# Gated delta-rule attention followed by a soft mixture-of-experts layer

A Trainium2 kernel in raw Bass, and a series of changes to it. Each change is traced through the code, then its result is given.

`attention` walks 16 chunks of 128 tokens for two groups of two batches. It normalises `x`, projects it, builds a masked triangular inverse by doubling and carries the state `R[g]` from chunk to chunk, storing `x1_dram`, `X_dram` and `XT_dram`. `moe` then walks four batches: it keeps the logits in `L`, forms shifted exponentials `E` in two passes of 512 slots, and feeds TensorE with fp16 high and low parts such as `Eh`/`El` and `hh`/`hl`. SP and the other queues move data, TensorE writes PSUM, and ScalarE, VectorE and Pool share the elementwise work. Most hand-overs are a semaphore raised on completion and awaited at a count built from the loop index, often with one initial increment as a credit; the attention semaphores are cleared before `moe` begins.

## The inputs

The reference program's inputs, by name, type and shape:

~~~text
L0_attn_x: float32 [4, 2048, 256]
L0_attn_Wq: float32 [256, 128]
L0_attn_bq: float32 [128]
L0_attn_Wk: float32 [256, 128]
L0_attn_bk: float32 [128]
L0_attn_Wv: float32 [256, 128]
L0_attn_bv: float32 [128]
L0_attn_Wa: float32 [256, 1]
L0_attn_ba: float32 [1]
L0_attn_Wb: float32 [256, 1]
L0_attn_bb: float32 [1]
L0_attn_Wg: float32 [256, 128]
L0_attn_bg: float32 [128]
L0_attn_Wo: float32 [128, 256]
L0_attn_bo: float32 [256]
L0_ffn_gamma_x: float32 [256]
L0_ffn_gamma_slot: float32 [256]
L0_ffn_slot_embeds: float32 [8, 128, 256]
L0_ffn_w1: float32 [256, 1024]
L0_ffn_w2: float32 [1024, 256]
~~~

## The kernel

This version passes the check below. Parts that the changes do not touch are left out, as marked.

~~~python
import math
from contextlib import ExitStack
import concourse.bass as bass
import numpy as np
from concourse import mybir
F32 = mybir.dt.float32
F16 = mybir.dt.float16
ALU = mybir.AluOpType
ACT = mybir.ActivationFunctionType
AX = mybir.AxisListType
P = 128
B = 4
T = 2048
D = 256
C = 128
KD = D // P
NCH = T // P
NG = 2
GB = B // NG
NL = 7
KVW = 2 * C + 2
LN_EPS = 1e-5
RMS_GUARD = 1e-24 / D
NORM_EPS2 = 1e-24
C_ID, C_MASK = 0, P
CONSTW = P * (1 + NL)
def constants():
    s, t = np.arange(P)[:, None], np.arange(P)[None, :]
    parts = [np.eye(P)]
    for l in range(NL):
        h = 1 << l
        m = (s // (2 * h) == t // (2 * h)) & (s // h % 2 == 0) & (t // h % 2 == 1)
        parts.append(m * (-1.0 if l == 0 else 1.0))
    return np.concatenate([np.asarray(p, np.float32) for p in parts], axis=1)
def attention(nc, io, x1_dram, X_dram, XT_dram):
    held = []
    with ExitStack() as ctx:
        def sb(name, shape, dt=F32):
            return ctx.enter_context(nc.sbuf_tensor(name, shape, dt))
        def per_group(name, shape, dt=F32):
            return [sb(f"{name}{g}", shape, dt) for g in range(NG)]
        def sem(name):
            held.append(ctx.enter_context(nc.semaphore("a_" + name)))
            return held[-1]
        def sems(name):
            return [sem(f"{name}{g}") for g in range(NG)]
        const = sb("a_const", [P, CONSTW])
        ident = const[:, C_ID:C_ID + P]
        ident16 = sb("a_ident16", [P, P], F16)
        wkv = sb("wkv", [P, KD, KVW])
        wqg = sb("wqg", [P, KD, 2 * C])
        wo = sb("wo", [P, D])
        bkv = sb("bkv", [P, KVW])
        bq = sb("bq", [P, 1])
        bg = sb("bg", [P, 1])
        bo = sb("bo", [P, D])
        neg_half = sb("a_neg_half", [P, GB])
        ln_eps = sb("a_ln_eps", [P, GB])
        zeros = sb("a_zeros", [P, P])
        x = per_group("x", [P, GB, D])
        xres = per_group("xres", [P, GB, D])
        stats = per_group("stats", [P, GB, 6])
        mv = per_group("mv", [P, GB, 2])
        rstd = per_group("rstd", [P, GB])
        xn = per_group("xn", [P, GB, D])
        xnT = per_group("xnT", [P, KD, GB, P])
        kvab = per_group("kvab", [P, GB, KVW])
        qT = per_group("qT", [P, GB, P])
        qTg = per_group("qTg", [P, GB, P])
# ... lines 70 to 80 left out
        M = per_group("M", [P, GB, P])
        moff = per_group("moff", [P, NL, GB, P])
        Z = per_group("Z", [P, GB, P])
        ZT = per_group("ZT", [P, GB, P])
        P1T = per_group("P1T", [P, GB, P])
        X0 = per_group("X0", [P, GB, C])
        S = per_group("S", [P, GB, C])
        R = per_group("R", [P, GB, C])
        U = per_group("U", [P, GB, C])
        UT = per_group("UT", [P, GB, P])
        PT = per_group("PT", [P, GB, P])
        OT = per_group("OT", [P, GB, P])
# ... lines 93 to 101 left out
        XT = per_group("XT", [P, 2, KD, GB, P], F16)
        bank = [[ctx.enter_context(nc.psum_tensor(f"a_bank{g}{n}", [P, 512], F32)) for n in range(4)]
                for g in range(NG)]
        def half(g, n, h=0):
            return bank[g][n][:, h * GB * P:(h + 1) * GB * P].rearrange("p (b t) -> p b t", b=GB)
# ... lines 107 to 111 left out
         U_ps, U_ok, R_ps, R_ok, UT_ps, UT_ok, sc_ps, PT_ok, OT_ps, OT_ok, y_ps, x1_ok, x1_out, stats2_ok, mv2_ok, guard_ok, var2_ok, rvar_ok, xf_ok, Xh_ok, Xl_ok, XT_ps, XT_ok,
         X_out) = [
            sems(n) for n in (
                "x_in x_read xres_ok stats_ok mv_ok rstd_a rstd_ok xn_ok xnT_ps xnT_ok kv_ps kv_ok qg_ps "
                "qg_ok ab_ok kn_ok krn_a krn_ok kh_ok abc_ps kT_ps kT_ok gam_ok gbc_ok scaled_ok khd_ok "
                "kk_ps M_ok z_half moff_ok ZT_ps ZT_ok P1T_ps P1T_ok Z_ps Z_ok kr_ps X0_ok S_ok "
                "U_ps U_ok R_ps R_ok UT_ps UT_ok sc_ps PT_ok OT_ps OT_ok y_ps x1_ok x1_out "
                "stats2_ok mv2_ok guard_ok var2_ok rvar_ok xf_ok Xh_ok Xl_ok XT_ps XT_ok X_out").split()]
        N_CONSTS = 13 * 16
        work = ExitStack()
        block = work.enter_context(nc.Block())
        @block.sync
        def _(sp):
            def bcast(v, n):
                return v.rearrange("(a n) -> a n", a=1).broadcast_to([P, n])
            for dst, src in (
                (const[:, :], io["const"]),
                (wkv[:, :, 0:C], io["L0_attn_Wk"].rearrange("(k p) n -> p k n", p=P)),
                (wkv[:, :, C:2 * C], io["L0_attn_Wv"].rearrange("(k p) n -> p k n", p=P)),
                (wkv[:, :, 2 * C:2 * C + 1], io["L0_attn_Wa"].rearrange("(k p) n -> p k n", p=P)),
                (wkv[:, :, 2 * C + 1:], io["L0_attn_Wb"].rearrange("(k p) n -> p k n", p=P)),
                (wqg[:, :, 0:C], io["L0_attn_Wq"].rearrange("(k p) n -> p k n", p=P)),
                (wqg[:, :, C:], io["L0_attn_Wg"].rearrange("(k p) n -> p k n", p=P)),
                (wo[:, :], io["L0_attn_Wo"]),
                (bkv[:, 0:C], bcast(io["L0_attn_bk"], C)),
                (bkv[:, C:2 * C], bcast(io["L0_attn_bv"], C)),
                (bkv[:, 2 * C:2 * C + 1], bcast(io["L0_attn_ba"], 1)),
                (bkv[:, 2 * C + 1:], bcast(io["L0_attn_bb"], 1)),
                (bo[:, :], bcast(io["L0_attn_bo"], D)),
            ):
                sp.dma_start(dst, src, allow_slow_non_contiguous=True).then_inc(consts_in, 16)
            def load(i, n):
                for g in range(NG):
                    sp.wait_ge(xn_ok[g], n)
                    sp.wait_ge(xres_ok[g], n)
                    sp.dma_start(x[g][:, :, :], io["L0_attn_x"][g * GB:(g + 1) * GB, bass.ds(i * P, P), :]
                                 .rearrange("b p d -> p b d")).then_inc(x_in[g], 16)
            def store_parts(i, n):
                for g in range(NG):
                    gb = slice(g * GB, (g + 1) * GB)
                    sp.wait_ge(Xh_ok[g], n)
                    sp.dma_start(X_dram[0, gb, bass.ds(i * P, P), :].rearrange("b p d -> p b d"),
                                 Xh[g][:, :, :]).then_inc(X_out[g], 16)
                    sp.wait_ge(Xl_ok[g], n)
                    sp.dma_start(X_dram[1, gb, bass.ds(i * P, P), :].rearrange("b p d -> p b d"),
                                 Xl[g][:, :, :]).then_inc(X_out[g], 16)
                    sp.wait_ge(consts_in, N_CONSTS)
                    sp.wait_ge(XT_ok[g], n)
                    sp.dma_start(XT_dram[:, :, gb, bass.ds(i * P, P)],
                                 XT[g][:, :, :, :, :].rearrange("p s k b t -> p (s k) b t")).then_inc(X_out[g], 16)
            load(0, 1)
            with sp.Fori(0, NCH - 1) as i:
                n = sp.snap(i + 1)
                load(n, i + 2)
                store_parts(i, n)
            store_parts(NCH - 1, NCH)
        @block.gpsimd
        def _(pool):
            pool.dma_start(bq[:, :], io["L0_attn_bq"].rearrange("(p n) -> p n", n=1),
                           allow_slow_non_contiguous=True).then_inc(cols_in, 16)
            pool.dma_start(bg[:, :], io["L0_attn_bg"].rearrange("(p n) -> p n", n=1),
                           allow_slow_non_contiguous=True).then_inc(cols_in, 16)
            pool.memset(ln_eps[:, :], LN_EPS)
            pool.memset(neg_half[:, :], -0.5).then_inc(pool_consts, 1)
            pool.wait_ge(pool_consts, 1)
            pool.wait_ge(consts_in, N_CONSTS)
            for g in range(NG):
                pool.sem_inc(xres_ok[g], 1)
            with pool.Fori(0, NCH) as i:
                n = pool.snap(i + 1)
                for g in range(NG):
                    pool.wait_ge(mv_ok[g], n)
                    pool.tensor_tensor(rstd[g][:, :], mv[g][:, :, 1], ln_eps[:, :], ALU.add).then_inc(rstd_a[g], 1)
                    pool.wait_ge(rstd_a[g], n)
                    pool.tensor_tensor(rstd[g][:, :], rstd[g][:, :], neg_half[:, :], ALU.pow).then_inc(rstd_ok[g], 1)
                for g in range(NG):
                    pool.wait_ge(x_in[g], 16 * n)
                    pool.wait_ge(x1_ok[g], n)
                    pool.tensor_tensor(xres[g][:, :, :], x[g][:, :, :],
                                       bo[:, :].rearrange("p (a d) -> p a d", a=1).broadcast_to([P, GB, D]),
                                       ALU.add).then_inc(xres_ok[g], 1)
                for g in range(NG):
                    pool.wait_ge(pool_consts, 1)
                    pool.wait_ge(kn_ok[g], n)
                    pool.tensor_scalar(krn[g][:, :], kn2[g][:, :], NORM_EPS2, None, ALU.max).then_inc(krn_a[g], 1)
                    pool.wait_ge(krn_a[g], n)
                    pool.tensor_tensor(krn[g][:, :], krn[g][:, :], neg_half[:, :], ALU.pow).then_inc(krn_ok[g], 1)
                for g in range(NG):
                    pool.wait_ge(gbc_ok[g], n)
                    pool.wait_ge(kT_ok[g], n)
                    pool.tensor_tensor(kTg[g][:, :, :], kT[g][:, :, :], gbc[g][:, :, :], ALU.mult)
                    pool.wait_ge(qg_ok[g], n)
                    pool.tensor_tensor(qTg[g][:, :, :], qT[g][:, :, :], gbc[g][:, :, :], ALU.mult)\
                        .then_inc(scaled_ok[g], 1)
                for g in range(NG):
                    pool.wait_ge(M_ok[g], n)
                    m0 = const[:, C_MASK:C_MASK + P].rearrange("p (a t) -> p a t", a=1).broadcast_to([P, GB, P])
                    pool.tensor_tensor(moff[g][:, 0], M[g][:, :, :], m0, ALU.mult).then_inc(z_half[g], 1)
                    pool.wait_ge(z_half[g], n)
                    pool.tensor_tensor(Z[g][:, :, :], moff[g][:, 0],
                                       ident.rearrange("p (a t) -> p a t", a=1).broadcast_to([P, GB, P]),
                                       ALU.add).then_inc(moff_ok[g], 1)
                for l in range(1, NL):
                    for g in range(NG):
                        ml = const[:, C_MASK + l * P:C_MASK + (l + 1) * P]
                        pool.tensor_tensor(moff[g][:, l], M[g][:, :, :],
                                           ml.rearrange("p (a t) -> p a t", a=1).broadcast_to([P, GB, P]),
                                           ALU.mult).then_inc(moff_ok[g], 1)
                for g in range(NG):
                    pool.wait_ge(var2_ok[g], n)
                    pool.tensor_tensor(rvar[g][:, :], var2[g][:, :], neg_half[:, :], ALU.pow).then_inc(rvar_ok[g], 1)
        @block.vector
        def _(dve):
            dve.wait_ge(consts_in, N_CONSTS)
            dve.tensor_copy(ident16[:, :], ident)
            dve.memset(zeros[:, :], 0.0).then_inc(dve_consts, 1)
            for g in range(NG):
                dve.memset(R[g][:, :, :], 0.0).then_inc(R_ok[g], 1)
            for g in range(NG):
                dve.sem_inc(xn_ok[g], 1)
                dve.sem_inc(x1_ok[g], 1)
            dve.wait_ge(dve_consts, 1)
            dve.wait_ge(consts_in, N_CONSTS)
            with dve.Fori(0, NCH) as i:
                n = dve.snap(i + 1)
                for g in range(NG):
                    dve.wait_ge(x_in[g], 16 * n)
                    for b in range(GB):
                        last = dve.bn_stats(stats[g][:, b, :], x[g][:, b, :])
                    last.then_inc(stats_ok[g], 1)
                    dve.wait_ge(dve_consts, 1)
                    dve.wait_ge(stats_ok[g], n)
                    for b in range(GB):
                        last = dve.bn_aggr(mv[g][:, b, :], stats[g][:, b, :])
                    last.then_inc(mv_ok[g], 1)
                for g in range(NG):
                    dve.wait_ge(rstd_ok[g], n)
                    for b in range(GB):
                        last = dve.tensor_scalar(xn[g][:, b, :], x[g][:, b, :], mv[g][:, b, 0:1],
                                                 rstd[g][:, b:b + 1], ALU.subtract, ALU.mult)
                    last.then_inc(xn_ok[g], 1)
                for g in range(NG):
                    dve.wait_ge(kv_ps[g], n)
# ... lines 255 to 294 left out
                for g in range(NG):
                    dve.wait_ge(R_ps[g], n)
                    dve.wait_ge(gbc_ok[g], n)
                    for b in range(GB):
                        last = dve.scalar_tensor_tensor(R[g][:, b, :], R[g][:, b, :], gbc[g][:, b, P - 1:P],
                                                        half(g, 0)[:, b, :], ALU.mult, ALU.add)
                    last.then_inc(R_ok[g], 1)
                for g in range(NG):
                    dve.wait_ge(sc_ps[g], n)
# ... lines 304 to 308 left out
                for g in range(NG):
# ... lines 310 to 312 left out
                    dve.tensor_tensor(x1[g][:, :, :], xres[g][:, :, :],
                                      bank[g][1][:, :].rearrange("p (b d) -> p b d", b=GB), ALU.add)\
                        .then_inc(x1_ok[g], 1)
                for g in range(NG):
                    dve.wait_ge(x1_ok[g], n + 1)
                    for b in range(GB):
                        last = dve.bn_stats(stats2[g][:, b, :], x1[g][:, b, :])
                    last.then_inc(stats2_ok[g], 1)
                    dve.wait_ge(dve_consts, 1)
                    dve.wait_ge(stats2_ok[g], n)
                    for b in range(GB):
# ... lines 324 to 338 left out
                    dve.wait_ge(X_out[g], 48 * n)
                    dve.tensor_tensor(Xl[g][:, :, :], xf[g][:, :, :], Xh[g][:, :, :], ALU.subtract)\
                        .then_inc(Xl_ok[g], 1)
        @block.scalar
        def _(act):
            act.wait_ge(cols_in, 32)
            for g in range(NG):
                act.sem_inc(x1_out[g], 16)
                act.sem_inc(X_out[g], 48)
            with act.Fori(0, NCH) as i:
                n = act.snap(i + 1)
                for g in range(NG):
                    act.wait_ge(xnT_ps[g], n)
                    act.copy(xnT[g][:, :, :, :].rearrange("p k b t -> p (k b t)"), bank[g][0][:, :])\
                        .then_inc(xnT_ok[g], 1)
                for g in range(NG):
                    act.wait_ge(kv_ok[g], n)
                    for b in range(GB):
                        last = act.activation(junk[g][:, b, :], kvab[g][:, b, 0:C], ACT.Square,
                                              accum_out=kn2[g][:, b:b + 1])
                    last.then_inc(kn_ok[g], 1)
                    act.activation(ab[g][:, :, :], kvab[g][:, :, 2 * C:], ACT.Sigmoid).then_inc(ab_ok[g], 1)
                for g in range(NG):
                    act.wait_ge(qg_ps[g], n)
                    act.activation(qT[g][:, :, :], half(g, 3, 0), ACT.Identity, bias=bq[:, 0:1])
                    act.activation(gateT[g][:, :, :], half(g, 3, 1), ACT.Sigmoid, bias=bg[:, 0:1])\
                        .then_inc(qg_ok[g], 1)
                for g in range(NG):
                    act.wait_ge(kT_ps[g], n)
                    act.copy(kT[g][:, :, :], half(g, 1)).then_inc(kT_ok[g], 1)
                for l in range(1, NL):
                    for g in range(NG):
                        act.wait_ge(ZT_ps[g], (NL - 1) * i + l)
                        act.copy(ZT[g][:, :, :], half(g, 3)).then_inc(ZT_ok[g], 1)
                    for g in range(NG):
                        act.wait_ge(P1T_ps[g], (NL - 1) * i + l)
                        act.copy(P1T[g][:, :, :], half(g, 0)).then_inc(P1T_ok[g], 1)
                for g in range(NG):
                    act.wait_ge(U_ps[g], n)
                    for b in range(GB):
                        last = act.activation(U[g][:, b, :], half(g, 3)[:, b, :], ACT.Identity,
                                              scale=ab[g][:, b, 1:2])
                    last.then_inc(U_ok[g], 1)
                for g in range(NG):
                    act.wait_ge(UT_ps[g], n)
                    act.copy(UT[g][:, :, :], half(g, 1)).then_inc(UT_ok[g], 1)
                for g in range(NG):
                    act.wait_ge(x1_ok[g], n + 1)
                    act.dma_start(x1_dram[g * GB:(g + 1) * GB, bass.ds(i * P, P), :].rearrange("b p d -> p b d"),
                                  x1[g][:, :, :]).then_inc(x1_out[g], 16)
                for g in range(NG):
                    act.wait_ge(xf_ok[g], n)
                    act.wait_ge(X_out[g], 48 * n)
                    act.copy(Xh[g][:, :, :], xf[g][:, :, :]).then_inc(Xh_ok[g], 1)
                for g in range(NG):
                    act.wait_ge(XT_ps[g], n)
                    act.copy(XT[g][:, :, :, :, :].rearrange("p s k b t -> p (s k b t)"),
                             bank[g][2][:, :].bitcast(F16)).then_inc(XT_ok[g], 1)
            for g in range(NG):
                act.wait_ge(x1_out[g], 16 * NCH + 16)
                act.wait_ge(X_out[g], 16 * 3 * NCH + 48)
        @block.tensor
        def _(pe):
            pe.wait_ge(consts_in, N_CONSTS)
            pe.wait_ge(dve_consts, 1)
            with pe.Fori(0, NCH) as i:
                n = pe.snap(i + 1)
                for g in range(NG):
                    pe.wait_ge(xn_ok[g], n + 1)
                    pe.wait_ge(R_ok[g], n)
                    for k in range(KD):
                        for b in range(GB):
# ... lines 411 to 511 left out
                    pe.wait_ge(Xl_ok[g], n)
                    bank16 = bank[g][2][:, :].bitcast(F16)
                    for s, part in enumerate((Xh, Xl)):
                        for k in range(KD):
                            for b in range(GB):
                                at = ((s * KD + k) * GB + b) * P
                                last = pe.transpose(bank16[:, at:at + P], part[g][:, b, k * P:(k + 1) * P],
                                                    ident16[:, :])
                    last.then_inc(XT_ps[g], 1)
        work.close()
        with nc.Block() as clearing:
            @clearing.gpsimd
            def _(pool):
                for s in held:
                    pool.sem_clear(s)
E_SLOTS = 1024
HID = 4 * D
NS = E_SLOTS // P
NT = T // P
HS = E_SLOTS // 2
QS = HS // P
NF = HID // P
XW = D + 1
XS = D + 2
WSCALE = 64.0
ESHIFT = 12 * math.log(2)
def moe(nc, io, x1_dram, X_dram, XT_dram, out):
    with ExitStack() as ctx:
        def sb(name, shape, dt=F32):
            return ctx.enter_context(nc.sbuf_tensor("m_" + name, shape, dt))
        def two(name, shape, dt=F32):
            return [sb(f"{name}{p}", shape, dt) for p in range(2)]
        def sem(name):
            return ctx.enter_context(nc.semaphore("m_" + name))
        def sems(name):
            return [sem(f"{name}{p}") for p in range(2)]
# ... lines 548 to 550 left out
        L = sb("L", [P, NT, E_SLOTS])
        X = sb("X", [P, 2, NT, XS], F16)
        XT = sb("XT", [P, 2 * KD, T], F16)
        seT = sb("seT", [P, 2, KD, E_SLOTS], F16)
        w1s = sb("w1s", [P, 2, KD, HID], F16)
        w2s = sb("w2s", [P, 2, NF, D], F16)
        gx = sb("gx", [P, D])
        gs = sb("gs", [P, D])
        gx_col = sb("gx_col", [P, KD])
        neg_half = sb("neg_half", [P, NS])
        slots_in = L[:, 0:2, :].rearrange("p a n -> p (a n)").rearrange("p (e d) -> p e d", d=D)
        w1_in = L[:, 2:4, :].rearrange("p a n -> p (a n)").rearrange("p (k n) -> p k n", k=KD)
        w2_in = L[:, 4:6, :].rearrange("p a n -> p (a n)").rearrange("p (f n) -> p f n", f=NF)
        slots_n = L[:, 6:8, :].rearrange("p a n -> p (a n)").rearrange("p (e d) -> p e d", d=D)
        slots_g = L[:, 8:10, :].rearrange("p a n -> p (a n)").rearrange("p (e d) -> p e d", d=D)
        w1_g = L[:, 10:12, :].rearrange("p a n -> p (a n)").rearrange("p (k n) -> p k n", k=KD)
        junk = L[:, 12:14, :].rearrange("p a n -> p (a n)").rearrange("p (e d) -> p e d", d=D)
        gxs = sb("gxs", [P, D])
        sp_h = L[:, 14, :].bitcast(F16).rearrange("p (e d) -> p e d", d=D)
        sp_l = L[:, 15, :].bitcast(F16).rearrange("p (e d) -> p e d", d=D)
# ... lines 571 to 580 left out
        E = two("E", [P, HS])
# ... lines 582 to 598 left out
        wide = [ctx.enter_context(nc.psum_tensor(f"m_wide{n}", [P, 1024], F32)) for n in range(4)]
# ... lines 600 to 616 left out
        N_IN = 7 * 16
        HB = NT // 2
# ... lines 619 to 621 left out
        def _(sp):
            def bcast(v, n):
                return v.rearrange("(a n) -> a n", a=1).broadcast_to([P, n])
            for dst, src in (
                (ident[:, :], io["const"][:, C_ID:C_ID + P]),
                (slots_in, io["L0_ffn_slot_embeds"].rearrange("e p d -> p e d")),
                (w1_in, io["L0_ffn_w1"].rearrange("(k p) n -> p k n", p=P)),
                (w2_in, io["L0_ffn_w2"].rearrange("(f p) n -> p f n", p=P)),
                (gx[:, :], bcast(io["L0_ffn_gamma_x"], D)),
                (gs[:, :], bcast(io["L0_ffn_gamma_slot"], D)),
                (gx_col[:, :], io["L0_ffn_gamma_x"].rearrange("(k p) -> p k", p=P)),
            ):
                sp.dma_start(dst, src, allow_slow_non_contiguous=True).then_inc(in_ok, 16)
            for p in range(2):
                sp.sem_inc(o_out[p], 16)
            with sp.Fori(0, B) as b:
                nb = sp.snap(b + 1)
                sp.wait_ge(cT_ps, nb)
                sp.dma_start(XT[:, :, :], XT_dram[:, :, b, :]).then_inc(XT_in, 16)
                done = sp.snap(sp.to_reg(2 * b + 1))
                sp.wait_ge(in_ok, N_IN)
                sp.wait_ge(acc_ps, done)
                with sp.Fori(0, NT) as j:
                    for s in range(2):
                        sp.dma_start(X[:, s, bass.ds(j, 1), 0:D].rearrange("q a d -> q (a d)"),
                                     X_dram[s, b, bass.ds(j * P, P), :]).then_inc(X_in, 16)
                with sp.Fori(0, HB) as h:
                    n = sp.snap(b * HB + h + 1)
                    for p in range(2):
                        sp.wait_ge(o_ok[p], n)
                        sp.dma_start(x1t[p][:, :], x1_dram[b, bass.ds(h * 2 * P + p * P, P), :])\
                            .then_inc(x1_in[p], 16)
                    for p in range(2):
                        sp.wait_ge(o_ok[p], n + 1)
                        sp.dma_start(out[b, bass.ds(h * 2 * P + p * P, P), :], o[p][:, :]).then_inc(o_out[p], 16)
            for p in range(2):
                sp.wait_ge(o_out[p], 16 * B * HB + 16)
        @block.gpsimd
        def _(pool):
            pool.memset(neg_half[:, :], -0.5)
            pool.memset(zero16[:, :], 0.0)
            for s in range(2):
                pool.memset(X[:, s, :, D:], 1.0 - s)
            pool.memset(Ph[:, :, D:], WSCALE)
            pool.memset(Pl[:, :, D:], 0.0).then_inc(pc, 1)
            pool.wait_ge(pc, 1)
            pool.wait_ge(sq_ok, 1)
            pool.tensor_scalar(sn2g[:, :], sn2[:, :], NORM_EPS2, None, ALU.max).then_inc(sn_g, 1)
            pool.wait_ge(sn_g, 1)
            pool.tensor_tensor(srn[:, :], sn2g[:, :], neg_half[:, :], ALU.pow).then_inc(srn_ok, 1)
            with pool.Fori(0, 2 * B) as s:
                with pool.Fori(0, HB) as h:
                    for p in range(2):
                        n = pool.snap(pool.to_reg(s * HB + h + 1))
                        pool.wait_ge(pc, 1)
                        pool.wait_ge(E_ok[p], n)
                        pool.wait_ge(B_ps[p], n)
                        pool.tensor_copy(Eh[p][:, :], E[p][:, :]).then_inc(Eh_ok[p], 1)
                for f in range(NF):
                    n = pool.snap(pool.to_reg(s * (NF // 2) + f // 2 + 1))
                    pool.wait_ge(pc, 1)
                    pool.wait_ge(hf_ok[f % 2], n)
                    pool.tensor_copy(hh[:, f, :], hf[f % 2][:, :]).then_inc(hh_ok[f % 2], 1)
        @block.vector
        def _(dve):
            dve.wait_ge(in_ok, N_IN)
            dve.tensor_copy(ident16[:, :], ident[:, :])
            dve.tensor_tensor(gxs[:, :], gx[:, :], gs[:, :], ALU.mult).then_inc(gxs_ok, 1)
            dve.wait_ge(srn_ok, 1)
            for e in range(NS):
                last = dve.tensor_scalar(slots_n[:, e, :], slots_in[:, e, :], srn[:, e:e + 1], math.sqrt(D),
                                         ALU.mult, ALU.mult)
# ... lines 694 to 720 left out
            with dve.Fori(0, B) as b:
                nb = dve.snap(b + 1)
                dve.memset(cmax[:, :], -3.0e38).then_inc(cm_ok, 1)
                with dve.Fori(0, HB) as h:
                    m = dve.snap(b * HB + h)
                    for p in range(2):
                        dve.wait_ge(L_ok[p], m + 2)
                        dve.wait_ge(cm_ok, 2 * m + nb + p)
                        dve.tensor_tensor(cmax[:, :], cmax[:, :], L[:, bass.ds(2 * h + p, 1), :]
                                          .rearrange("q a n -> q (a n)"), ALU.max).then_inc(cm_ok, 1)
                        dve.tensor_reduce(rmax[:, bass.ds(2 * h + p, 1)], L[:, bass.ds(2 * h + p, 1), :]
                                          .rearrange("q a n -> q (a n)"), AX.X, ALU.max, negate=True)\
                            .then_inc(rm_ok, 1)
                dve.wait_ge(rm_ok, NT * nb)
                dve.tensor_scalar(nrm[:, :], rmax[:, :], ESHIFT, None, ALU.add).then_inc(A_dve, 1)
                dve.wait_ge(cT_ps, nb + 1)
                dve.tensor_reduce(mcol[:, :], wide[2][:, :].rearrange("q (e t) -> q e t", t=P), AX.X, ALU.max)\
                    .then_inc(mc_ok, 1)
                dve.wait_ge(mc_ok, nb)
                dve.tensor_scalar(mcs[:, :], mcol[:, :], ESHIFT, None, ALU.subtract).then_inc(mcs_ok, 1)
                with dve.Fori(0, 2) as v:
                    s = dve.snap(2 * b + v)
                    def shifted(h, p):
                        dve.wait_ge(El_ok[p], s * HB + h + 1)
                        dve.tensor_tensor(Dm[p][:, :],
                                          L[:, bass.ds(2 * h + p, 1), bass.ds(v * HS, HS)]
                                          .rearrange("q a n -> q (a n)"),
                                          Mb[:, bass.ds(v * HS, HS)], ALU.subtract).then_inc(D_ok[p], 1)
                    def low(h, p):
                        n = s * HB + h + 1
                        dve.wait_ge(Eh_ok[p], n)
                        dve.tensor_tensor(El[p][:, :], E[p][:, :], Eh[p][:, :], ALU.subtract).then_inc(El_ok[p], 1)
# ... lines 753 to 773 left out
                    for f in range(NF):
                        dve.wait_ge(hh_ok[f % 2], s * (NF // 2) + f // 2 + 1)
                        dve.tensor_tensor(hl[:, f, :], hf[f % 2][:, :], hh[:, f, :], ALU.subtract)\
                            .then_inc(hl_ok[f % 2], 1)
# ... lines 778 to 783 left out
                def low_weights(h, p):
                    n = b * HB + h + 1
                    dve.wait_ge(Th_ok[p], n)
                    dve.tensor_tensor(Tl[p][:, :], tp[p][:, :], Th[p][:, :], ALU.subtract).then_inc(Tl_ok[p], 1)
                def finish(h, p):
                    n = b * HB + h + 1
                    dve.wait_ge(co_ps[p], n)
                    dve.reciprocal(cden[p][:, :], co[p][:, D:D + 1]).then_inc(cd_ok[p], 1)
                    dve.wait_ge(cd_ok[p], n)
                    dve.wait_ge(x1_in[p], 16 * n)
                    dve.wait_ge(o_out[p], 16 * n)
                    dve.scalar_tensor_tensor(o[p][:, :], co[p][:, 0:D], cden[p][:, 0:1], x1t[p][:, :],
                                             ALU.mult, ALU.add).then_inc(o_ok[p], 1)
# ... lines 797 to 806 left out
        def _(act):
            act.wait_ge(in_ok, N_IN)
            for e in range(NS):
                last = act.activation(junk[:, e, :], slots_in[:, e, :], ACT.Square, accum_out=sn2[:, e:e + 1])
# ... lines 811 to 819 left out
            with act.Fori(0, B) as b:
                nb = act.snap(b + 1)
                with act.Fori(0, HB) as h:
                    m = act.snap(b * HB + h + 1)
                    for p in range(2):
                        act.wait_ge(pc, 1)
                        act.wait_ge(lg_ps[p], m)
                        act.copy(L[:, bass.ds(2 * h + p, 1), :].rearrange("q a n -> q (a n)"), lg[p][:, :])\
                            .then_inc(L_ok[p], 1)
                act.wait_ge(Mb_ps, nb)
                act.copy(Mb[:, :], wide[3][:, :]).then_inc(Mb_ok, 1)
                with act.Fori(0, 2) as v:
                    s = act.snap(2 * b + v)
                    with act.Fori(0, HB) as h:
                        for p in range(2):
                            act.wait_ge(D_ok[p], s * HB + h + 1)
                            act.activation(E[p][:, :], Dm[p][:, :], ACT.Exp).then_inc(E_ok[p], 1)
                    act.wait_ge(sT_ps, s + 1)
                    act.copy(sTh[:, :, :].rearrange("q k n -> q (k n)"), wide[2][:, :]).then_inc(sTh_ok, 1)
                    for f in range(NF):
                        n = s * (NF // 2) + f // 2 + 1
                        act.wait_ge(up_ps[f % 2], n)
                        act.wait_ge(hl_ok[f % 2], n)
                        act.activation(hf[f % 2][:, :], up[f % 2], ACT.Gelu, scale=1.0 / WSCALE)\
                            .then_inc(hf_ok[f % 2], 1)
                    for q in range(QS):
                        act.wait_ge(pc, 1)
                        act.wait_ge(dn_ps[q % 2], s * (QS // 2) + q // 2 + 1)
                        act.copy(Ph[:, bass.ds(v * QS + q, 1), 0:D].rearrange("q a n -> q (a n)"), down[q % 2])\
                            .then_inc(Ph_ok[q % 2], 1)
                def weights(h, p):
                    n = act.snap(b * HB + h + 1)
                    act.wait_ge(pc, 1)
                    act.wait_ge(tp_ps[p], n)
                    act.activation(Ec[p][:, :], L[:, bass.ds(2 * h + p, 1), :].rearrange("q a n -> q (a n)"),
                                   ACT.Exp, bias=nrm[:, bass.ds(2 * h + p, 1)]).then_inc(Ec_ok[p], 1)
                def high(h, p):
                    n = b * HB + h + 1
                    act.wait_ge(tp_ps[p], n + 1)
                    act.copy(Th[p][:, :], tp[p][:, :]).then_inc(Th_ok[p], 1)
                act.wait_ge(A_dve, nb)
                weights(0, 0)
                with act.Fori(0, HB - 1) as h:
                    weights(h, 1)
                    high(h, 0)
                    weights(h + 1, 0)
                    high(h, 1)
                weights(HB - 1, 1)
                high(HB - 1, 0)
                high(HB - 1, 1)
        @block.tensor
        def _(pe):
            pe.wait_ge(pc, 1)
            pe.wait_ge(sll_ok, 1)
            for e in range(NS):
# ... lines 875 to 883 left out
            pe.wait_ge(set_up, 1)
            for p in range(2):
                pe.sem_inc(B_ps[p], 1)
                pe.sem_inc(tp_ps[p], 1)
            pe.sem_inc(cT_ps, 1)
            pe.sem_inc(acc_ps, 1)
            with pe.Fori(0, B) as b:
                nb = pe.snap(b + 1)
                pe.wait_ge(XT_in, 16 * nb)
                turned = pe.snap(pe.to_reg(HB * b + 1))
                pe.wait_ge(pc, 1)
                for p in range(2):
                    pe.wait_ge(Tl_ok[p], turned)
                with pe.Fori(0, HB) as h:
                    m = pe.snap(b * HB + h + 1)
                    for p in range(2):
                        pe.wait_ge(L_ok[p], m)
                        for j in range(2):
                            c = 0
                            for k in range(KD):
                                for sx, ss in parts3:
                                    last = pe.matmul(lg[p][:, j * 512:(j + 1) * 512],
# ... lines 906 to 909 left out
                        last.then_inc(lg_ps[p], 1)
                pe.wait_ge(cm_ok, (NT + 1) * nb)
                for p in range(2):
                    pe.wait_ge(o_ok[p], HB * b + 1)
                for e in range(NS):
                    last = pe.transpose(wide[2][:, e * P:(e + 1) * P], cmax[:, e * P:(e + 1) * P], ident[:, :])
                last.then_inc(cT_ps, 1)
                pe.wait_ge(mcs_ok, nb)
                for e in range(NS):
                    last = pe.transpose(wide[3][:, e * P:(e + 1) * P], mcs[:, e:e + 1].broadcast_to([P, P]),
                                        ident[:, :])
                last.then_inc(Mb_ps, 1)
                arrived = pe.snap(pe.to_reg(32 * NT * nb))
                pe.wait_ge(pc, 1)
                pe.wait_ge(X_in, arrived)
                with pe.Fori(0, 2) as v:
                    s = pe.snap(2 * b + v)
                    pe.wait_ge(sl_ok, s + 1)
                    for p in range(2):
                        pe.wait_ge(L_ok[p], HB * nb + 1)
                    for q in range(QS):
                        pe.matmul(acc[q], zero16[:, 0:P], zero16[:, :], start=True, stop=False)
                    with pe.Fori(0, HB) as h:
                        for p in range(2):
# ... lines 934 to 936 left out
                            for q in range(QS):
                                qs = slice(q * P, (q + 1) * P)
                                for e, sx in ((Eh, 0), (Eh, 1), (El, 0)):
                                    last = pe.matmul(acc[q], e[p][:, qs],
                                                     X[:, sx, bass.ds(j, 1), 0:XW].rearrange("q a n -> q (a n)"),
                                                     start=False, stop=False)
                            last.then_inc(B_ps[p], 1)
                    for q in range(QS):
                        last = pe.matmul(acc[q], zero16[:, 0:P], zero16[:, :], start=False, stop=True)
                    last.then_inc(acc_ps, 1)
                    pe.wait_ge(sl_ok, s + 2)
                    pe.wait_ge(Pl_ok[1], s * (QS // 2) + 1)
# ... lines 949 to 955 left out
                    for f in range(NF):
                        if f >= 2:
                            pe.wait_ge(hf_ok[f % 2], s * (NF // 2) + f // 2)
                        c = 0
                        for k in range(KD):
# ... lines 961 to 965 left out
                    for p in range(2):
                        pe.wait_ge(hl_ok[p], (s + 1) * (NF // 2) + 1)
                    hT = (hh, hl)
                    for q in range(QS):
# ... lines 970 to 978 left out
                def turn(h, p):
                    n = b * HB + h + 1
                    pe.wait_ge(Ec_ok[p], n)
                    pe.wait_ge(Tl_ok[p], n)
                    for e in range(NS):
                        last = pe.transpose(tp[p][:, e * P:(e + 1) * P], Ec[p][:, e * P:(e + 1) * P], ident[:, :])
                    last.then_inc(tp_ps[p], 1)
                def combine(h, p):
                    n = b * HB + h + 1
                    pe.wait_ge(Tl_ok[p], n + 1)
                    pe.wait_ge(o_ok[p], n)
                    c = 0
                    for e in range(NS):
                        es = slice(e * P, (e + 1) * P)
                        for a, pp in ((Th, Ph), (Th, Pl), (Tl, Ph)):
                            last = pe.matmul(co[p], a[p][:, es], pp[:, e, 0:XW], start=(c == 0),
                                             stop=(c == 3 * NS - 1))
                            c += 1
                    last.then_inc(co_ps[p], 1)
# ... lines 998 to 1008 left out
def build(nc, io, out):
    with ExitStack() as ctx:
        x1_dram = nc.dram_tensor("x1_dram", (B, T, D), F32, kind="Internal").ap()
        X_dram = nc.dram_tensor("X_dram", (2, B, T, D), F16, kind="Internal").ap()
        XT_dram = nc.dram_tensor("XT_dram", (P, 2 * KD, B, T), F16, kind="Internal").ap()
        attention(nc, io, x1_dram, X_dram, XT_dram)
        moe(nc, io, x1_dram, X_dram, XT_dram, out)
_INS = ["L0_attn_x", "L0_attn_Wq", "L0_attn_bq", "L0_attn_Wk", "L0_attn_bk", "L0_attn_Wv", "L0_attn_bv",
        "L0_attn_Wa", "L0_attn_ba", "L0_attn_Wb", "L0_attn_bb", "L0_attn_Wg", "L0_attn_bg", "L0_attn_Wo",
        "L0_attn_bo", "L0_ffn_gamma_x", "L0_ffn_gamma_slot", "L0_ffn_slot_embeds", "L0_ffn_w1", "L0_ffn_w2"]
def kernel(**inputs):
# ... lines 1020 to 1025 left out
    for name in _INS + ["const"]:
        a = _np.ascontiguousarray(constants() if name == "const" else inputs[name])
        arrays[f"in_{name}_dram"] = a
        io[name] = nc.dram_tensor(f"in_{name}_dram", a.shape, _mybir.dt.from_np(a.dtype), kind="ExternalInput").ap()
    out = nc.dram_tensor("out_0_dram", (B, T, D), F32, kind="ExternalOutput").ap()
# ... lines 1031 to 1034 left out
~~~

## The check

Each version is built for the chip and then run in the instruction-level simulator with its race detector on. The run must end, and the outputs must be finite and agree with the reference within bounds. A version can fail by a data race (a PSUM bank conflict among them), a semaphore race, a deadlock, NaN or inf, wrong values, a read of memory that it has not written, or a refusal by the build. The simulator fills memory that was never written with NaN and refuses most reads of bytes that still belong to an earlier tile.

## Change 1, to the kernel above

~~~diff
--- before.py
+++ after.py
@@ -33,15 +33,13 @@
         parts.append(m * (-1.0 if l == 0 else 1.0))
     return np.concatenate([np.asarray(p, np.float32) for p in parts], axis=1)
 def attention(nc, io, x1_dram, X_dram, XT_dram):
-    held = []
     with ExitStack() as ctx:
         def sb(name, shape, dt=F32):
             return ctx.enter_context(nc.sbuf_tensor(name, shape, dt))
         def per_group(name, shape, dt=F32):
             return [sb(f"{name}{g}", shape, dt) for g in range(NG)]
         def sem(name):
-            held.append(ctx.enter_context(nc.semaphore("a_" + name)))
-            return held[-1]
+            return ctx.enter_context(nc.semaphore("a_" + name))
         def sems(name):
             return [sem(f"{name}{g}") for g in range(NG)]
         const = sb("a_const", [P, CONSTW])
@@ -118,8 +116,7 @@
                 "U_ps U_ok R_ps R_ok UT_ps UT_ok sc_ps PT_ok OT_ps OT_ok y_ps x1_ok x1_out "
                 "stats2_ok mv2_ok guard_ok var2_ok rvar_ok xf_ok Xh_ok Xl_ok XT_ps XT_ok X_out").split()]
         N_CONSTS = 13 * 16
-        work = ExitStack()
-        block = work.enter_context(nc.Block())
+        block = ctx.enter_context(nc.Block())
         @block.sync
         def _(sp):
             def bcast(v, n):
@@ -155,7 +152,6 @@
                     sp.wait_ge(Xl_ok[g], n)
                     sp.dma_start(X_dram[1, gb, bass.ds(i * P, P), :].rearrange("b p d -> p b d"),
                                  Xl[g][:, :, :]).then_inc(X_out[g], 16)
-                    sp.wait_ge(consts_in, N_CONSTS)
                     sp.wait_ge(XT_ok[g], n)
                     sp.dma_start(XT_dram[:, :, gb, bass.ds(i * P, P)],
                                  XT[g][:, :, :, :, :].rearrange("p s k b t -> p (s k) b t")).then_inc(X_out[g], 16)
@@ -222,14 +218,12 @@
                     pool.tensor_tensor(rvar[g][:, :], var2[g][:, :], neg_half[:, :], ALU.pow).then_inc(rvar_ok[g], 1)
         @block.vector
         def _(dve):
+            dve.memset(zeros[:, :], 0.0)
             dve.wait_ge(consts_in, N_CONSTS)
             dve.tensor_copy(ident16[:, :], ident)
-            dve.memset(zeros[:, :], 0.0).then_inc(dve_consts, 1)
             for g in range(NG):
-                dve.memset(R[g][:, :, :], 0.0).then_inc(R_ok[g], 1)
-            for g in range(NG):
-                dve.sem_inc(xn_ok[g], 1)
-                dve.sem_inc(x1_ok[g], 1)
+                last = dve.memset(R[g][:, :, :], 0.0)
+            last.then_inc(dve_consts, 1)
             dve.wait_ge(dve_consts, 1)
             dve.wait_ge(consts_in, N_CONSTS)
             with dve.Fori(0, NCH) as i:
@@ -518,12 +512,6 @@
                                 last = pe.transpose(bank16[:, at:at + P], part[g][:, b, k * P:(k + 1) * P],
                                                     ident16[:, :])
                     last.then_inc(XT_ps[g], 1)
-        work.close()
-        with nc.Block() as clearing:
-            @clearing.gpsimd
-            def _(pool):
-                for s in held:
-                    pool.sem_clear(s)
 E_SLOTS = 1024
 HID = 4 * D
 NS = E_SLOTS // P
@@ -638,13 +626,10 @@
                 nb = sp.snap(b + 1)
                 sp.wait_ge(cT_ps, nb)
                 sp.dma_start(XT[:, :, :], XT_dram[:, :, b, :]).then_inc(XT_in, 16)
-                done = sp.snap(sp.to_reg(2 * b + 1))
-                sp.wait_ge(in_ok, N_IN)
-                sp.wait_ge(acc_ps, done)
-                with sp.Fori(0, NT) as j:
-                    for s in range(2):
-                        sp.dma_start(X[:, s, bass.ds(j, 1), 0:D].rearrange("q a d -> q (a d)"),
-                                     X_dram[s, b, bass.ds(j * P, P), :]).then_inc(X_in, 16)
+                sp.wait_ge(acc_ps, 2 * b + 1)
+                for s in range(2):
+                    sp.dma_start(X[:, s, :, 0:D], X_dram[s, b].rearrange("(j p) d -> p j d", p=P))\
+                        .then_inc(X_in, 16)
                 with sp.Fori(0, HB) as h:
                     n = sp.snap(b * HB + h + 1)
                     for p in range(2):
@@ -672,15 +657,14 @@
             with pool.Fori(0, 2 * B) as s:
                 with pool.Fori(0, HB) as h:
                     for p in range(2):
-                        n = pool.snap(pool.to_reg(s * HB + h + 1))
+                        n = pool.snap(s * HB + h + 1)
                         pool.wait_ge(pc, 1)
                         pool.wait_ge(E_ok[p], n)
                         pool.wait_ge(B_ps[p], n)
                         pool.tensor_copy(Eh[p][:, :], E[p][:, :]).then_inc(Eh_ok[p], 1)
                 for f in range(NF):
-                    n = pool.snap(pool.to_reg(s * (NF // 2) + f // 2 + 1))
                     pool.wait_ge(pc, 1)
-                    pool.wait_ge(hf_ok[f % 2], n)
+                    pool.wait_ge(hf_ok[f % 2], s * (NF // 2) + f // 2 + 1)
                     pool.tensor_copy(hh[:, f, :], hf[f % 2][:, :]).then_inc(hh_ok[f % 2], 1)
         @block.vector
         def _(dve):
@@ -890,10 +874,8 @@
             with pe.Fori(0, B) as b:
                 nb = pe.snap(b + 1)
                 pe.wait_ge(XT_in, 16 * nb)
-                turned = pe.snap(pe.to_reg(HB * b + 1))
-                pe.wait_ge(pc, 1)
                 for p in range(2):
-                    pe.wait_ge(Tl_ok[p], turned)
+                    pe.wait_ge(Tl_ok[p], HB * b + 1)
                 with pe.Fori(0, HB) as h:
                     m = pe.snap(b * HB + h + 1)
                     for p in range(2):
@@ -919,9 +901,7 @@
                     last = pe.transpose(wide[3][:, e * P:(e + 1) * P], mcs[:, e:e + 1].broadcast_to([P, P]),
                                         ident[:, :])
                 last.then_inc(Mb_ps, 1)
-                arrived = pe.snap(pe.to_reg(32 * NT * nb))
-                pe.wait_ge(pc, 1)
-                pe.wait_ge(X_in, arrived)
+                pe.wait_ge(X_in, 32 * nb)
                 with pe.Fori(0, 2) as v:
                     s = pe.snap(2 * b + v)
                     pe.wait_ge(sl_ok, s + 1)
~~~

This change drops `held` and the closing `sem_clear` block, removes the initial increments of `R_ok`, `xn_ok` and `x1_ok`, loads `X` with two DMAs per batch, and simplifies several waits. Two things are to be checked: whether every `moe` semaphore starts from the value that its waits assume, and whether the first waits on `xn_ok`, `x1_ok` and `R_ok` can be met by the increments present.

The kernel's `pool.sem_clear(s)` over `held` returned each attention counter to zero before `moe` took its own. The changed text has no such block, so, unless lines not printed clear it, a counter handed on to `moe` keeps its attention total. That risk lies behind the end of the attention block, and is met only if attention ends.

SP's `load(0, 1)` begins with `sp.wait_ge(xn_ok[g], n)` at n = 1, ahead of the DMA that raises `x_in[g]`. The remaining `last.then_inc(xn_ok[g], 1)` stands in VectorE's loop, behind `dve.wait_ge(x_in[g], 16 * n)`, which asks for 16 from that very DMA. So `xn_ok[0]` is 0 against 1, and `x_in[0]` is 0 against 16: SP waits for VectorE and VectorE for SP. TensorE needs `xn_ok[0]` at 2, Pool needs `mv_ok[0]` from VectorE, and ScalarE needs `xnT_ps[0]`.

The lost credits on `x1_ok` and `R_ok` are further faults. Pool asks for `x1_ok[0]` at 1 and TensorE for `R_ok[0]` at 1, but both stand behind waits that the missing `x` load already blocks.

Verdict: it deadlocks.

Result: the version deadlocked.

~~~text
DeadlockException: Deadlock detected!
simulate(): machine quiescent with 23 timeline(s) still parked — deadlock:
  core 0 I-164: parked on SemWait { wait: SyncWait { sync_type: semaphore, id: 112, ant_name: Some("a_mv_ok0"), wait_mode: sem_ge_reg, wait_value: None, wait_reg: Some("Pool_tmp_161") }, receive_overhead_ns: 35 }
  core 0 I-166: parked on DeviceAcquire { device: Engine { engine: Pool, component: WAIT_STAGE }, role: OTHER, parts: DeviceParts { mask: 65535, mode: 0 } }
  core 0 I-168: parked on DeviceAcquire { device: Engine { engine: Pool, component: WAIT_STAGE }, role: OTHER, parts: DeviceParts { mask: 65535, mode: 0 } }
  core 0 I-170: parked on DeviceAcquire { device: Engine { engine: Pool, component: WAIT_STAGE }, role: OTHER, parts: DeviceParts { mask: 65535, mode: 0 } }
[cut]
~~~

## Change 2, to the kernel above

~~~diff
--- before.py
+++ after.py
@@ -57,6 +57,7 @@
         neg_half = sb("a_neg_half", [P, GB])
         ln_eps = sb("a_ln_eps", [P, GB])
         zeros = sb("a_zeros", [P, P])
+        table = sb("a_table", [P, 1])
         x = per_group("x", [P, GB, D])
         xres = per_group("xres", [P, GB, D])
         stats = per_group("stats", [P, GB, 6])
@@ -345,6 +346,8 @@
             for g in range(NG):
                 act.sem_inc(x1_out[g], 16)
                 act.sem_inc(X_out[g], 48)
+            act.wait_ge(dve_consts, 1)
+            act.activation(table[:, :], zeros[:, 0:1], ACT.Sigmoid)
             with act.Fori(0, NCH) as i:
                 n = act.snap(i + 1)
                 for g in range(NG):
@@ -558,6 +561,7 @@
         gs = sb("gs", [P, D])
         gx_col = sb("gx_col", [P, KD])
         neg_half = sb("neg_half", [P, NS])
+        table = sb("table", [P, 2])
         slots_in = L[:, 0:2, :].rearrange("p a n -> p (a n)").rearrange("p (e d) -> p e d", d=D)
         w1_in = L[:, 2:4, :].rearrange("p a n -> p (a n)").rearrange("p (k n) -> p k n", k=KD)
         w2_in = L[:, 4:6, :].rearrange("p a n -> p (a n)").rearrange("p (f n) -> p f n", f=NF)
@@ -830,18 +834,38 @@
                 act.copy(Mb[:, :], wide[3][:, :]).then_inc(Mb_ok, 1)
                 with act.Fori(0, 2) as v:
                     s = act.snap(2 * b + v)
-                    with act.Fori(0, HB) as h:
-                        for p in range(2):
-                            act.wait_ge(D_ok[p], s * HB + h + 1)
-                            act.activation(E[p][:, :], Dm[p][:, :], ACT.Exp).then_inc(E_ok[p], 1)
+                    act.activation(table[:, 0:1], zero16[:, 0:1], ACT.Exp)
+                    def exps(h, p):
+                        act.wait_ge(D_ok[p], s * HB + h + 1)
+                        act.activation(E[p][:, :], Dm[p][:, :], ACT.Exp).then_inc(E_ok[p], 1)
+                    def high_exps(h, p):
+                        n = s * HB + h + 1
+                        act.wait_ge(E_ok[p], n)
+                        act.wait_ge(B_ps[p], n)
+                        act.copy(Eh[p][:, :], E[p][:, :]).then_inc(Eh_ok[p], 1)
+                    exps(0, 0)
+                    with act.Fori(0, HB - 1) as h:
+                        exps(h, 1)
+                        high_exps(h, 0)
+                        exps(h + 1, 0)
+                        high_exps(h, 1)
+                    exps(HB - 1, 1)
+                    high_exps(HB - 1, 0)
+                    high_exps(HB - 1, 1)
                     act.wait_ge(sT_ps, s + 1)
                     act.copy(sTh[:, :, :].rearrange("q k n -> q (k n)"), wide[2][:, :]).then_inc(sTh_ok, 1)
-                    for f in range(NF):
+                    def hidden(f):
                         n = s * (NF // 2) + f // 2 + 1
                         act.wait_ge(up_ps[f % 2], n)
                         act.wait_ge(hl_ok[f % 2], n)
                         act.activation(hf[f % 2][:, :], up[f % 2], ACT.Gelu, scale=1.0 / WSCALE)\
                             .then_inc(hf_ok[f % 2], 1)
+                    hidden(0)
+                    for f in range(NF):
+                        if f + 1 < NF:
+                            hidden(f + 1)
+                        act.wait_ge(hf_ok[f % 2], s * (NF // 2) + f // 2 + 1)
+                        act.copy(hh[:, f, :], hf[f % 2][:, :]).then_inc(hh_ok[f % 2], 1)
                     for q in range(QS):
                         act.wait_ge(pc, 1)
                         act.wait_ge(dn_ps[q % 2], s * (QS // 2) + q // 2 + 1)
@@ -858,6 +882,7 @@
                     act.wait_ge(tp_ps[p], n + 1)
                     act.copy(Th[p][:, :], tp[p][:, :]).then_inc(Th_ok[p], 1)
                 act.wait_ge(A_dve, nb)
+                act.activation(table[:, 1:2], zero16[:, 0:1], ACT.Exp)
                 weights(0, 0)
                 with act.Fori(0, HB - 1) as h:
                     weights(h, 1)
~~~

This change adds ScalarE copies into `Eh` and `hh`, interleaved through `exps`, `high_exps` and `hidden`, adds small `table` activations, and leaves the Pool loop as it stands. Two things are to be checked: whether `Eh`, `hh` and their semaphores `Eh_ok` and `hh_ok` advance exactly once per step across all engines, and whether the waits in `hidden(f + 1)` can be met before `hh` for `f` is copied.

At step 1 with p = 0, ScalarE's `high_exps` and Pool's loop both wait for `E_ok[0]` at 1, raised by `exps(0, 0)`, and `B_ps[0]` at 1, supplied by `pe.sem_inc(B_ps[p], 1)`. Both then write all of `Eh[0]` and both raise `Eh_ok[0]`. Neither waits on a count that the other's copy raises, so the two writes are unordered. `Eh_ok[0]` gains 2 per step; `low`, asking for 1, passes after one copy. If that copy is ScalarE's, `El_ok` and `D_ok` can then release `exps(1, 0)`, which may overwrite `E[0]` while Pool's copy still reads it.

TensorE asks for `hl_ok[p]` at `(s + 1) * (NF // 2) + 1` after four increments per pass, so that count runs one ahead. `hidden(2)` asks for 2, which needs `hl` for f = 0, whose `hh` copy was issued one iteration before. The waits in `hidden(f + 1)` can be met.

`hh[:, f, :]` has the same two unordered writers. The eight steps of `Eh` come first in each pass, so the collision on `Eh[0]` is met first.

Verdict: it fails with a data race.

Result: the version failed with a data race.

~~~text
RaceCondition: Single-core race (core 0)
WRITE(m_Eh0) without proper synchronization with prior op WRITE(m_Eh0) which is Activation instruction #838, but this WRITE is only synchronized with Activation instructions through #836.
Prior Instruction I-1685 : ACT TensorCopy wait:S[m_B_ps0]>=R[Activation_tmp_1679] out=[dt.float16@m_Eh0_set:[[512, 128], [1, 512]]] in=[dt.float32@m_E0_set:[[512, 128], [1, 512]]]  update:S[m_Eh_ok0]++1
Current Instruction I-1164 :  PL TensorCopy wait:S[m_B_ps0]>=R[Pool_Pool_tmp_1157_snap_1159] out=[dt.float16@m_Eh0_set:[[512, 128], [1, 512]]] in=[dt.float32@m_E0_set:[[512, 128], [1, 512]]]  update:S[m_Eh_ok0]++1
~~~

## Change 3, to the kernel above

~~~diff
--- before.py
+++ after.py
@@ -638,13 +638,10 @@
                 nb = sp.snap(b + 1)
                 sp.wait_ge(cT_ps, nb)
                 sp.dma_start(XT[:, :, :], XT_dram[:, :, b, :]).then_inc(XT_in, 16)
-                done = sp.snap(sp.to_reg(2 * b + 1))
-                sp.wait_ge(in_ok, N_IN)
-                sp.wait_ge(acc_ps, done)
-                with sp.Fori(0, NT) as j:
-                    for s in range(2):
-                        sp.dma_start(X[:, s, bass.ds(j, 1), 0:D].rearrange("q a d -> q (a d)"),
-                                     X_dram[s, b, bass.ds(j * P, P), :]).then_inc(X_in, 16)
+                sp.wait_ge(acc_ps, 2 * b + 1)
+                for s in range(2):
+                    sp.dma_start(X[:, s, :, 0:D], X_dram[s, b].rearrange("(j p) d -> p j d", p=P))\
+                        .then_inc(X_in, 16)
                 with sp.Fori(0, HB) as h:
                     n = sp.snap(b * HB + h + 1)
                     for p in range(2):
~~~

This change replaces the inner loop of `X` loads with two whole-batch DMAs, waits on `acc_ps` with a direct expression, and drops a wait on `in_ok`. Two things are to be checked: whether the `acc_ps` wait keeps each load from overwriting `X` while it is still read, and whether the increments of `X_in` per batch match the count `arrived` that TensorE waits for.

`acc_ps` starts at 1 from `pe.sem_inc(acc_ps, 1)` and gains 1 on the closing matmul of each of two `v` passes, so `2 * b + 1` marks the end of the `acc` matmuls of batch b - 1. The Trainium skill, under "TensorE: Matmul & The Clock Gate", states that matmuls complete in program order, so every earlier read of `X` is over. The loads counted by `in_ok` fill `ident`, views of `L`, `gx`, `gs` and `gx_col`, and none fills `X`. This place holds.

Each batch now issues two DMAs of 16: `X_in` gets 32 in batch 0 and 128 over all four. `arrived` is still `32 * NT * nb`, which is 32 × 16 × 1 = 512.

TensorE stops at that wait with 32. SP enters its `h` loop, issues the two `x1t` loads and waits for `o_ok[0]` at n + 1 = 2. `finish(0, 0)` on VectorE raises it, but first needs `co_ps[0]` at 1. `combine(0, 0)` raises that on TensorE, after the `v` loop it has not entered. VectorE in fact stops earlier, at the second step of `low`, which asks for `Eh_ok[0]` at 2; Pool's copy for it asks for `B_ps[0]` at 2, and TensorE raises that inside the same `v` loop. The circle TensorE, SP, VectorE, Pool, TensorE is closed.

Verdict: it deadlocks.

Result: the version deadlocked.

~~~text
DeadlockException: Deadlock detected!
simulate(): machine quiescent with 9 timeline(s) still parked — deadlock:
  Core 0: DVE waits for PL, PL waits for PE, PE waits for SP, SP waits for DVE.
  The program has branches, so an instruction said to be still to come may never run.
  Core 0: DVE is stuck at I-1353 (TensorTensor, kernel.py:749): m_Eh_ok0 (Sem215) is 1 and must be >= 2. PL I-1132 (TensorCopy, kernel.py:676) adds 1 on each pass of its loop, and PL is stuck in that loop at I-1132.
  Core 0: PL is stuck at I-1132 (TensorCopy, kernel.py:676): m_B_ps0 (Sem211) is 1 and must be >= 2. PE I-2063 (Matmult, kernel.py:937) would add 1, but comes 25 instructions after I-2005, where PE is stuck.
[cut]
~~~

## Change 4, to the kernel above

~~~diff
--- before.py
+++ after.py
@@ -155,7 +155,6 @@
                     sp.wait_ge(Xl_ok[g], n)
                     sp.dma_start(X_dram[1, gb, bass.ds(i * P, P), :].rearrange("b p d -> p b d"),
                                  Xl[g][:, :, :]).then_inc(X_out[g], 16)
-                    sp.wait_ge(consts_in, N_CONSTS)
                     sp.wait_ge(XT_ok[g], n)
                     sp.dma_start(XT_dram[:, :, gb, bass.ds(i * P, P)],
                                  XT[g][:, :, :, :, :].rearrange("p s k b t -> p (s k) b t")).then_inc(X_out[g], 16)
@@ -638,13 +637,10 @@
                 nb = sp.snap(b + 1)
                 sp.wait_ge(cT_ps, nb)
                 sp.dma_start(XT[:, :, :], XT_dram[:, :, b, :]).then_inc(XT_in, 16)
-                done = sp.snap(sp.to_reg(2 * b + 1))
-                sp.wait_ge(in_ok, N_IN)
-                sp.wait_ge(acc_ps, done)
-                with sp.Fori(0, NT) as j:
-                    for s in range(2):
-                        sp.dma_start(X[:, s, bass.ds(j, 1), 0:D].rearrange("q a d -> q (a d)"),
-                                     X_dram[s, b, bass.ds(j * P, P), :]).then_inc(X_in, 16)
+                sp.wait_ge(acc_ps, 2 * b + 1)
+                for s in range(2):
+                    sp.dma_start(X[:, s, :, 0:D], X_dram[s, b].rearrange("(j p) d -> p j d", p=P))\
+                        .then_inc(X_in, 16)
                 with sp.Fori(0, HB) as h:
                     n = sp.snap(b * HB + h + 1)
                     for p in range(2):
@@ -672,7 +668,7 @@
             with pool.Fori(0, 2 * B) as s:
                 with pool.Fori(0, HB) as h:
                     for p in range(2):
-                        n = pool.snap(pool.to_reg(s * HB + h + 1))
+                        n = pool.snap(s * HB + h + 1)
                         pool.wait_ge(pc, 1)
                         pool.wait_ge(E_ok[p], n)
                         pool.wait_ge(B_ps[p], n)
@@ -890,10 +886,8 @@
             with pe.Fori(0, B) as b:
                 nb = pe.snap(b + 1)
                 pe.wait_ge(XT_in, 16 * nb)
-                turned = pe.snap(pe.to_reg(HB * b + 1))
-                pe.wait_ge(pc, 1)
                 for p in range(2):
-                    pe.wait_ge(Tl_ok[p], turned)
+                    pe.wait_ge(Tl_ok[p], HB * b + 1)
                 with pe.Fori(0, HB) as h:
                     m = pe.snap(b * HB + h + 1)
                     for p in range(2):
@@ -919,9 +913,7 @@
                     last = pe.transpose(wide[3][:, e * P:(e + 1) * P], mcs[:, e:e + 1].broadcast_to([P, P]),
                                         ident[:, :])
                 last.then_inc(Mb_ps, 1)
-                arrived = pe.snap(pe.to_reg(32 * NT * nb))
-                pe.wait_ge(pc, 1)
-                pe.wait_ge(X_in, arrived)
+                pe.wait_ge(X_in, 32 * nb)
                 with pe.Fori(0, 2) as v:
                     s = pe.snap(2 * b + v)
                     pe.wait_ge(sl_ok, s + 1)
~~~

This change loads `X` with two DMAs per batch, sets TensorE's wait on `X_in` to `32 * nb`, passes several counts as direct expressions, and drops waits on `consts_in`, `in_ok` and `pc`. Two things are to be checked: whether `X_in` reaches `32 * nb` only when both loads of that batch have landed, and whether the remaining waits order every access that the dropped ones ordered.

Each batch issues two DMAs, s = 0 and s = 1, each adding 16 to `X_in`, and row `j * P + p` still lands in `X[p, s, j]`. The next pair waits for `acc_ps` at `2 * b + 1`. That count starts at 1 and gains 1 per `v` pass, on closing matmuls that TensorE reaches only after its own `X_in` wait. So batch nb starts from exactly 32 × (nb - 1), and `32 * nb` needs all 16 increments of both its loads.

The same `acc_ps` count orders the overwrite of `X` behind its readers, since matmuls complete in program order. `in_ok` counts seven loads, none into `X`. The `XT_dram` store reads `XT[g]` behind `XT_ok[g]`, which follows transposes that TensorE issues after its own `consts_in` and `dve_consts` waits.

TensorE's block opens with `pe.wait_ge(pc, 1)`, so the two repeats added nothing, even for Pool's memset of `X[:, s, :, D:]`. `s * HB + h + 1` and `HB * b + 1` keep their former values. Every ordering remains.

Verdict: it passes the check.

Result: the version passed the check.
